# A change to a kernel

A Trainium2 kernel in raw Bass. Each change is traced through the code before it is run; then its result is given, and at the end why.

## The inputs

From the reference program:

~~~python
kernel_name = 'mk_adj_resnorm_d4_adj_r2_a13b54'
~~~

The reference program's inputs, by name, type and shape:

~~~text
x: float32 [4096, 128]
adj: float32 [4096, 4096]
L0_gnn_t: float32 [1]
L0_gnn_alpha: float32 [1]
L0_gnn_W: float32 [128, 128]
L0_gnn_b: float32 [128]
L1_gnn_W_msg: float32 [128, 128]
L1_gnn_b_msg: float32 [128]
L1_gnn_W_ih: float32 [384, 128]
L1_gnn_W_hh: float32 [384, 128]
L1_gnn_b_ih: float32 [384]
L1_gnn_b_hh: float32 [384]
L2_gnn_weight: float32 [128, 128]
L2_gnn_att_src: float32 [1, 4, 32]
L2_gnn_att_dst: float32 [1, 4, 32]
L2_gnn_bias: float32 [128]
L3_gnn_W: float32 [128, 128]
L3_gnn_B: float32 [128]
L3_gnn_mu: float32 [1]
L3_gnn_sigma: float32 [1]
~~~

## The kernel

This version passes the check below. Parts that the changes do not touch are left out, as marked.

~~~python
import concourse.bass as bass
from concourse import mybir
from contextlib import ExitStack
P = 128
N = 4096
F = 128
NT = N // P
CH = 512
NCH = N // CH
TPC = CH // P
TPB = 4
NBLK = NT // TPB
BW = TPB * CH
RING = 4
HEADS = 4
FO = F // HEADS
NTAU = 4
KEPT = NBLK // 2
EPS = 1e-5
CUTOFF = 0.5
TINY = 2.0 ** -60
W0T, WMT, WIT, WHT, W2T, W2N, W3N, WEND = 0, 128, 256, 640, 1024, 1152, 1280, 1408
C_BM, C_BI, C_BH, C_AD, C_AS, C_DG, CEND = 0, 1, 4, 7, 8, 9, 41
R_B0, R_B2, R_B3, R_AL, R_MU, R_SG, REND = 0, 128, 256, 384, 385, 386, 387
LN_EXP = "natural_log_exp_and_others"
HEAD_ORDER = (3, 2, 1, 0)
MASKED = 3
LATE = NT - TPC
HALF = 2
ODD = NT // 2
EXTRA = (8, 14, 20, 26)
MOVED = EXTRA[1::2]
PLAIN = ((0, NT, 6), (4, NT, 6), (2, NT, 30))
FRESH = (0, 2, 6)
STORED = (1, 3, 5, 7, 4)
EARLY = 4
NF = len(FRESH)
NS = len(STORED)
NM = NCH * NF
PER_L0, PER_L1, PER_L2, PER_L3 = 23, 21, 15, 18
# ... lines 41 to 47 stand in the diff
    return sum(1 + half_masked(i) for i in range(nt + 1))
def squares_before(nt):
    return masked_squares(nt - 1) if nt > 0 else -sum(1 + half_masked(i) for i in range(nt, 0))
class Order:
    def __init__(self, eng, sem):
        self.eng, self.sem, self.base, self.k = eng, sem, 0, 0
    def step(self, ins):
        ins.then_inc(self.sem, 1)
        self.k += 1
    def settle(self):
        self.eng.wait_ge(self.sem, self.base + self.k)
    def enter(self, c, first, per):
        self.start, self.per = self.base + self.k, per
        self.base, self.k = self.start + (c - first) * per, 0
    def leave(self, iterations):
        assert self.k == self.per, (self.k, self.per)
        self.base, self.k = self.start + iterations * self.per, 0
def gnn_layers_kernel(nc, adjT, adj, x_nat, x_T, wpack, cpack, rpack, out):
    fp32 = mybir.dt.float32
    ALU = mybir.AluOpType
    ACT = mybir.ActivationFunctionType
    ctx = ExitStack()
    with ctx:
        def sb(name, shape):
            return ctx.enter_context(nc.sbuf_tensor(name, shape, fp32))
        def sem(name):
            return ctx.enter_context(nc.semaphore(name))
        xa = sb("xa", [P, N])
        xb = sb("xb", [P, N])
        xt = sb("xt", [P, N])
        gat = sb("gat", [P, N])
        ring = sb("ring", [P, RING, TPB, CH])
# ... lines 80 to 83 left out
        inv = work[:, :].rearrange("p (s w) -> p s w", s=NBLK)
# ... lines 85 to 144 left out
        ps = ctx.enter_context(nc.psum_tensor("ps", [P, 8, CH], fp32))
        bank = [ps[:, i, :] for i in range(8)]
        rowacc = ps[:, 4:8, :].rearrange("p a q -> p (a q)")
# ... lines 148 to 163 left out
        def with_logits(t0, t1, last):
            pair = ps[:, 6:8, 0:2 * (F + 2 * HEADS)] if last else ps[:, 1:3, 0:2 * (F + 2 * HEADS)]
# ... lines 166 to 168 left out
        def fresh(m):
            return ring[:, m % RING, :, :].rearrange("p t q -> p (t q)")
# ... lines 171 to 186 left out
        s_wp, s_cp, s_rp, s_xt, s_xt_rest = (sem("in_" + n) for n in ("weights", "columns", "rows", "xT", "xT_rest"))
        x_parts = (0, N // 8, N // 4, N // 2, N)
        s_xa = [sem(f"in_x_{i}") for i in range(RING)]
        blk_in = [sem(f"block_in_{s}") for s in range(RING)]
        s_ident, s_ones, s_bc_ps, s_bc, s_att, s_wd_ps, s_wd, s_consts, s_dt, s_dy0, s_dy1, s_dsig, s_sdg = (
            sem(n) for n in ("ident", "ones", "rows_spread", "rows_kept", "att_masked", "wd_product", "wd_kept",
                             "consts", "diag_cut", "diag_seed", "diag_inverse", "diag_s", "diag_kept"))
        dve_order, act_order = sem("dve_order"), sem("act_order")
        l0_mult, l0_sum, l0_fold, l0_acc_taken, l0_deg, l0_proj, l0_var, l0_seed, l0_norm, l0_tr, \
            l0_xt_kept, l0_x_kept = (sem("l0_" + n) for n in (
                "block_multiplied", "block_summed", "rows_folded", "acc_taken", "degree", "projected",
                "variance", "rstd_seed", "normed", "transposed", "xT_kept", "x_kept"))
        kp_cut, kp_seed, kp_inv, kp_s = (sem("kept_" + n) for n in ("cut", "seed", "inverse", "s"))
        kp_out = [sem(f"kept_stored_{j}") for j in range(KEPT)]
        kp_in = [sem(f"kept_loaded_{j}") for j in range(NS)]
        l1_mult, l1_acc_taken, l1_msg_ps, l1_msg, l1_rz, l1_n_ps, l1_gates, l1_npre, l1_n, l1_pre, l1_pre_tr, l1_var, \
            l1_seed, l1_norm, l1_tr, l1_xt, l1_xt_kept, l1_x_kept, l1_g_ps, l1_exps, l1_g = (
                sem("l1_" + n) for n in (
                    "block_multiplied", "acc_taken", "message_product", "message", "rz_products", "n_products", "gates",
                    "n_argument", "n", "residual", "residual_transposed", "variance", "rstd_seed", "normed",
                    "transposed", "xT_staged", "xT_kept", "x_kept", "g_products", "exps", "g_kept"))
        l2_d, l2_vnext, l2_v, l2_tau, l2_sq_g, l2_low, l2_mult, l2_acc_taken, l2_tail_tr, l2_var, l2_seed, l2_rstd, \
            l2_norm, l2_tr, l2_xt, l2_x_kept, l2_h_ps, l2_h = (sem("l2_" + n) for n in (
                "d_spread", "v_next", "v_live", "tau", "squared_pool", "low_complete", "tile_multiplied",
                "acc_taken", "tail_transposed", "variance", "rstd_seed", "rstd", "normed", "transposed",
                "xT_staged", "x_kept", "h_product", "h_kept"))
        l2_den_read, l2_den_taken, l2_low_taken, l2_consts, l2_a_sq, l2_c_sq, l2_den_tr, l2_rden = (
            sem("l2_" + n) for n in ("denominators_read", "denominators_taken", "low_taken", "constants", "a_squared", "c_squared",
                                     "denominators_transposed", "denominators_inverted"))
        s_sel = sem("selections")
        l2_ready, l2_late = sem("l2_first_constants"), sem("l2_late_constants")
        l2_v_tr, l2_v_rows, l2_v_out, l2_v_in = (
            sem("l2_v_" + n) for n in ("transposed", "rows_kept", "stored", "loaded"))
        s_w0x = sem("first_weight_scaled")
# ... lines 221 to 226 stand in the diff
            sem("l3_" + n) for n in ("cut", "seed", "inverse", "s", "block_multiplied", "acc_taken", "transposed",
                                     "variance", "rstd_seed", "normed", "stored"))
        def block_loaded(eng, layer, c, b):
            eng.wait_ge(blk_in[b % RING], 16 * (NBLK // RING * (layer * NCH + c) + b // RING + 1))
        block = ctx.enter_context(nc.Block())
        @block.sync
        def _(sp):
            def load(src, c, b):
                sp.dma_start(ring[:, b % RING, :, :].rearrange("p t q -> p (t q)"),
                             src[bass.ds(c * NBLK + b, 1)].rearrange("a p w -> (a p) w")).then_inc(blk_in[b % RING], 16)
            for b in range(RING):
                q = slice(x_parts[b], x_parts[b + 1])
                sp.dma_start(xa[:, q], x_nat[:, q]).then_inc(s_xa[b], 16)
                load(adjT, 0, b)
            sp.dma_start(wp[:, :], wpack).then_inc(s_wp, 16)
            def summed(c, b):
                if b in (2, 3, 5):
                    sp.wait_ge(l0_sum_g, 2 * c + (2 if b == 5 else 1))
                elif b == 0:
                    sp.wait_ge(l0_copied, c + 1)
                else:
                    sp.wait_ge(l0_sum, 4 * c + {1: 1, 4: 2, 6: 3, 7: 4}[b])
                if b == EARLY:
                    sp.wait_ge(e_cut, c + 1)
            for k in range(RING, NCH * NBLK + RING):
                sp.wait_ge(l0_mult, k - RING + 1)
                summed((k - RING) // NBLK, (k - RING) % NBLK)
                load(adjT, k // NBLK % NCH, k % NBLK)
                if k == RING + 1:
                    sp.dma_start(xt[:, 0:2 * CH], x_T[:, 0:2 * CH]).then_inc(s_xt, 16)
            def layer1(c, b):
                if b % 2:
                    sp.wait_ge(kp_cut, c * NBLK + (b - RING + 1))
                sp.wait_ge(l1_mult, c * NBLK + (b - RING + 1))
                load(adjT, c, b)
            for b in range(RING, NBLK):
                layer1(0, b)
            with sp.Fori(1, NCH) as c:
                for b in range(NBLK):
                    layer1(c, b)
            for b in range(RING):
                sp.wait_ge(l1_mult, NCH * NBLK - RING + b + 1)
                if b % 2:
                    sp.wait_ge(kp_cut, NCH * NBLK - RING + b + 1)
                load(adj, 0, b)
            def layer2(c, b):
                sp.wait_ge(l2_mult, c * NT + (b - RING + 1) * TPB)
# ... lines 274 to 278 left out
            for b in range(RING, NBLK):
# ... lines 280 to 282 left out
            with sp.Fori(1, NCH - 1) as c:
                for b in range(NBLK):
                    layer2(c, b)
                    if b == RING:
                        load_v(c + 1)
            for b in range(NBLK):
                layer2(NCH - 1, b)
            def load_r(m):
                sp.dma_start(fresh(m), adjT[m // NF * NBLK + FRESH[m % NF]]).then_inc(blk_in[m % RING], 16)
            def load_s(c, b):
                sp.dma_start(inv[:, b, :], s_dram[c * NS + STORED.index(b)]).then_inc(kp_in[STORED.index(b)], 16)
            for m in range(RING - 1):
                sp.wait_ge(l2_mult, NCH * NT - (RING - 1 - m) * TPB)
# ... lines 296 to 305 left out
            load_r(RING - 1)
# ... lines 307 to 310 left out
            for c in range(NCH):
                for b in range(NBLK):
                    if b in FRESH:
                        m = c * NF + FRESH.index(b)
                        if m + RING < NM:
                            sp.wait_ge(l3_inv, m + 1)
                            load_r(m + RING)
# ... lines 318 to 329 left out
        def _(pool):
# ... lines 331 to 361 left out
            def square(c, first=False):
                for nt in range(NT):
                    k = 2 if half_masked(nt) else 3
                    pool.wait_ge(l2_tau, (c * NT + (nt + 1)) * HEADS)
# ... lines 366 to 369 left out
                    a = ring[:, nt // TPB % RING, nt % TPB, :]
# ... lines 371 to 378 left out
        def _(pe):
            mm = nc.tensor.matmul
            def transpose(dst, src_, done):
                for t in range(TPC):
                    last = nc.tensor.transpose(dst[:, t * P:(t + 1) * P], src_[:, t * P:(t + 1) * P], ident[:, :])
                last.then_inc(done, 1)
            def spread_rows():
                pe.wait_ge(s_rp, 16)
                pe.wait_ge(s_ones, 1)
                mm(bank[1][:, 0:REND], ones[0:1, :], rp[0:1, :], start=True, stop=True).then_inc(s_bc_ps, 1)
            def setup():
                pe.wait_ge(s_wp, 16)
                pe.wait_ge(s_att, 1)
                mm(bank[2], wp[:, W2N:W2N + F], attd[:, :, :].rearrange("p h m -> p (h m)"), start=True, stop=True)
                mm(bank[3][:, 0:2 * HEADS], wp[:, W2N:W2N + F], atts[:, :], start=True, stop=True).then_inc(s_wd_ps, 1)
                pe.wait_ge(s_ident, 2)
            def products(to, x, b, done):
                for t in range(TPB):
                    jt = b * TPB + t
                    last = mm(to, x[:, jt * P:(jt + 1) * P], ring[:, b % RING, t, :],
                              start=(jt == 0), stop=(jt == NT - 1))
                last.then_inc(done, 1)
            def l0_degree(c):
                pe.wait_ge(l0_fold, c + 1)
                for t in range(TPC):
                    last = mm(bank[2][:, t:t + 1], rows[:, t * P:(t + 1) * P], ones[:, 0:1], start=True, stop=True)
                last.then_inc(l0_deg, 1)
            def l0_project(c):
                if c == 0:
                    pe.wait_ge(s_xt, 16)
# ... lines 409 to 416 stand in the diff
                    mm(bank[1][:, q], agg2[:, q], wp[:, W0T:W0T + F], start=True, stop=False)
                    last = mm(bank[1][:, q], xt[:, c * CH + t * P:c * CH + (t + 1) * P], w0x, start=False, stop=True)
                last.then_inc(l0_proj, 1)
            def l0_transpose(c):
                pe.wait_ge(l0_norm, c + 1)
                transpose(bank[1], xb[:, c * CH:(c + 1) * CH], l0_tr)
            def l0_chunk(c, tail):
                for b in range(NBLK):
                    block_loaded(pe, 0, c, b)
                    if tail and b == 0 and c > 1:
                        pe.wait_ge(l0_acc_taken, c - 1)
                    if not tail and b < RING:
                        pe.wait_ge(s_xa[b], 16)
                    products(l0_acc(c), xa, b, l0_mult)
                    if not tail and b == RING + 1:
                        setup()
                    if tail and b == 0:
                        l0_project(c - 1)
                    if tail and b == 1:
                        l0_degree(c - 1)
                    if tail and b == 5:
                        l0_transpose(c - 1)
            spread_rows()
            l0_chunk(0, tail=False)
            pe.wait_ge(s_bc, 1)
            pe.wait_ge(s_wd, 2)
            l0_chunk(1, tail=True)
            for c in range(2, NCH):
                l0_chunk(c, tail=True)
            def l2_spread(c, h, to):
                mm(to, wd[:, h, :], xt[:, chunk(c)], start=True, stop=True).then_inc(l2_d, 1)
# ... lines 448 to 450 left out
            def l1_products(c, first):
                if not first:
                    pe.wait_ge(l1_g, c)
                pe.wait_ge(l1_msg, c + 1)
                for g in range(2):
                    mm(bank[2 + g], wp[:, WIT + g * F:WIT + (g + 1) * F], t0[:, :], start=True, stop=False)
                    last = mm(bank[2 + g], wp[:, WHT + g * F:WHT + (g + 1) * F], xt[:, chunk(c)],
# ... lines 458 to 460 left out
                mm(bank[5], wp[:, WHT + 2 * F:WHT + 3 * F], xt[:, chunk(c)], start=True, stop=True)\
# ... lines 462 to 468 left out
            def l1_attend(c):
# ... lines 470 to 472 left out
                for t in range(TPC):
                    last = mm(to[t // 2][:, t % 2 * wide:(t % 2 + 1) * wide],
                              xt[:, c * CH + t * P:c * CH + (t + 1) * P], w2s, start=True, stop=True)
                last.then_inc(l1_g_ps, 1)
            def l1_chunk(c, tail, first=False, first_tail=False):
                for b in range(NBLK):
# ... lines 479 to 481 left out
                    if first and b == NBLK - 1:
# ... lines 483 to 545 left out
                              start=True, stop=True)
                last.then_inc(l2_h_ps, 1)
            def l2_den(c, nt, tail):
                flags = dict(start=(nt == 0), stop=(nt == NT - 1))
                slot = nt % NTAU
                if tail and nt == 0:
                    pe.wait_ge(l2_den_taken, c)
                if not tail and nt == LATE:
                    pe.wait_ge(l2_late, 1)
                pe.wait_ge(l2_tau, (c * NT + (nt + 1)) * HEADS)
                for h in range(HALF):
                    if nt == 0:
                        mm(bank[5][h * FO:h * FO + 3, :], wd_z[:, h, :], tau[:, slot, h, :], **flags)
                    else:
                        mm(bank[5][h * FO:h * FO + 1, :], en[:, nt, h:h + 1], tau[:, slot, h, :], **flags)
                if nt in MOVED:
                    x = MOVED.index(nt)
                    mm(bank[5][0:3, :], wd_s[:, x, 0, :], tau[:, slot, HALF, :], **flags)
                    mm(bank[5][FO:FO + 3, :], wd_s[:, x, 1, :], tau[:, slot, MASKED, :], **flags)\
                        .then_inc(l2_den_read, 1)
                    return
                mm(bank[5][HALF * FO:HALF * FO + 2, :], wd_h[:, nt, :], tau[:, slot, HALF, :], **flags)
                mm(bank[5][MASKED * FO:MASKED * FO + 3, :], wd_m[:, nt, :], tau[:, slot, MASKED, :],
                   start=(nt == 0), stop=False).then_inc(l2_den_read, 1)
            def l2_low_sums(c, nt, tail):
                slot, a = nt % NTAU, ring[:, nt // TPB % RING, nt % TPB, :]
                g_m = gat[:, nt * P + MASKED * FO:nt * P + (MASKED + 1) * FO]
                flags = dict(start=(nt == 0), stop=(nt == NT - 1))
# ... lines 574 to 580 stand in the diff
                    pe.wait_ge(l2_a_sq, c * NT + (nt + 1))
                    mm(bank[7][FO:2 * FO, :], g_m, a_sq[slot][:, :], **flags)
                    mm(bank[7][2 * FO:3 * FO, :], neg_h[:, nt // 2 * FO:(nt // 2 + 1) * FO], tau2[:, slot, HALF, :],
                       start=False, stop=(nt == NT - 1))
                else:
                    pe.wait_ge(l2_a_sq, c * NT + (nt + 2))
                    mm(bank[7][FO:2 * FO, :], g_m, a_sq[slot][:, :], **flags)
                    after = nt + 1
                    mm(bank[7][2 * FO:3 * FO, :], gat[:, after * P + HALF * FO:after * P + (HALF + 1) * FO],
                       a_sq[after % NTAU][:, :], start=(nt == 0), stop=False)
                if nt in EXTRA:
                    x = EXTRA.index(nt)
                    mm(bank[7][2 * FO:3 * FO, :], wgx[:, 1, x, :], tau2[:, slot, HALF, :], start=False, stop=False)
                    mm(bank[7][3 * FO:4 * FO, :], gat[:, nt * P + HALF * FO:nt * P + (HALF + 1) * FO],
                       a_sq[slot][:, :], start=(x == 0), stop=(x == len(EXTRA) - 1))
                last = mm(bank[5][MASKED * FO:MASKED * FO + 3, :], wd_a[:, nt, :], a, start=False, stop=(nt == NT - 1))
                if nt == NT - 1:
                    last.then_inc(l2_low, 1)
            def l2_num(c, nt, tail):
                flags = dict(start=(nt == 0), stop=(nt == NT - 1))
                slot = nt % NTAU
                if tail and nt == 0:
                    pe.wait_ge(l2_acc_taken, c)
                pe.wait_ge(l2_sq_g, c * NT + (nt + 1))
                for h in range(HEADS):
                    if h == MASKED:
                        g = wg[:, nt * FO:(nt + 1) * FO]
                    elif h == HALF and nt in EXTRA:
                        g = wgx[:, 0, EXTRA.index(nt), :]
# ... lines 610 to 615 left out
            def l2_chunk(c, tail):
                for nt in range(NT):
# ... lines 618 to 627 left out
                    if tail and nt == 16:
                        l2_transpose(c - 1)
                    if tail and nt == 18:
                        l2_project(c - 1)
                    if not tail and nt == TPB:
                        l2_transpose_v()
            pe.wait_ge(l1_xt, NCH)
            pe.wait_ge(l2_ready, 1)
            pe.wait_ge(s_sel, 1)
            l2_chunk(0, tail=False)
            for c in range(1, NCH):
                l2_chunk(c, tail=True)
            l2_num(NCH - 1, NT - 1, True)
            def l3_transpose(c):
                pe.wait_ge(l3_acc_taken, c + 1)
                if c > 0:
                    pe.wait_ge(l3_norm, c)
                transpose(bank[7], agg, l3_tr)
            def l3_block(c, b):
                order = block_order(c)
                if b in FRESH:
                    pe.wait_ge(l3_s, c * NF + FRESH.index(b) + 1)
                else:
                    pe.wait_ge(kp_in[STORED.index(b)], 16 * (c + 1))
                for t in range(TPB):
                    jt = b * TPB + t
                    last = mm(sum_bank(c), xt[:, jt * P:(jt + 1) * P], inv[:, b, t * CH:(t + 1) * CH],
                              start=(b == order[0] and t == 0), stop=(b == order[-1] and t == TPB - 1))
# ... lines 656 to 662 stand in the diff
                    l2_tail_numerators(NCH - 1)
                if i == 3:
                    l2_transpose(NCH - 1)
                if i == 4:
                    l2_project(NCH - 1)
            def l3_last_block(b):
                order = block_order(NCH - 1)
                if b in FRESH:
                    pe.wait_ge(l3_s, (NCH - 1) * NF + FRESH.index(b) + 1)
                else:
                    pe.wait_ge(kp_in[STORED.index(b)], 16 * NCH)
                for i in range(2):
                    q = half(i)
                    for t in range(TPB):
                        jt = b * TPB + t
                        last = mm(half_sum(i)[:, q], xt[:, jt * P:(jt + 1) * P],
                                  inv[:, b, t * CH + q.start:t * CH + q.stop],
                                  start=(b == order[0] and t == 0), stop=(b == order[-1] and t == TPB - 1))
                    if b == order[-1]:
                        last.then_inc(half_mult, 1)
            def l3_last_transpose(i):
                pe.wait_ge(half_taken, i + 1)
                if i == 1:
                    pe.wait_ge(l3_norm, NCH - 1)
                for t in range(i * TPC // 2, (i + 1) * TPC // 2):
                    last = nc.tensor.transpose(half_bank(i)[:, t * P:(t + 1) * P], agg[:, t * P:(t + 1) * P], ident[:, :])
                last.then_inc(half_tr, 1)
            for c in range(1, NCH):
                for b in block_order(c):
                    if c == NCH - 1:
# ... lines 693 to 699 stand in the diff
        @block.scalar
        def _(act):
            o = Order(act, act_order)
            fn = nc.scalar.activation
            act.dma_start(rp[:, :], rpack).then_inc(s_rp, 16)
            act.dma_start(cp[:, :], cpack).then_inc(s_cp, 16)
            act.preload_act_table_set(LN_EXP)
            def l0_copy(c):
                block_loaded(act, 0, c, 0)
                if c > 0:
                    act.wait_ge(l0_sum, 4 * c)
                fn(rowacc, ring[:, 0, :, :].rearrange("p t q -> p (t q)"), ACT.Copy).then_inc(l0_copied, 1)
            act.wait_ge(s_bc_ps, 1)
            fn(bc[:, :], bank[1][:, 0:REND], ACT.Copy).then_inc(s_bc, 1)
            act.wait_ge(s_consts, 1)
            act.wait_ge(s_dt, 1)
            o.step(fn(dtmp[:, 1, :], dtmp[:, 0, :], ACT.Ln, bias=tinyc))
            o.settle()
            fn(dtmp[:, 1, :], dtmp[:, 1, :], ACT.Exp, scale=-1.0).then_inc(s_dy0, 1)
            act.wait_ge(s_dy1, 1)
            o.step(fn(dtmp[:, 1, :], dtmp[:, 1, :], ACT.Square, bias=rmu))
            o.settle()
            fn(dtmp[:, 1, :], dtmp[:, 1, :], ACT.Exp, scale=nk).then_inc(s_dsig, 1)
            l0_copy(0)
            act.wait_ge(s_wd_ps, 1)
# ... lines 725 to 731 stand in the diff
                o.settle()
                fn(y0[:, :], lg[:, :], ACT.Exp, scale=-0.5).then_inc(seed, 1)
            def l0_take(c, first=False):
                act.wait_ge(l0_mult, (c + 1) * NBLK)
                if not first:
                    act.wait_ge(l0_proj, c)
                fn(agg2[:, :], l0_acc(c), ACT.Copy, scale=bc[:, R_AL:R_AL + 1]).then_inc(l0_acc_taken, 1)
            def l0_rstd_seed(c):
                act.wait_ge(l0_var, c + 1)
                o.step(fn(lg[:, :], l0_ve, ACT.Ln))
                o.settle()
                o.step(fn(y0[:, :], lg[:, :], ACT.Exp, scale=-0.5))
                o.settle()
                fn(n1[:, :], y0[:, :], ACT.Square).then_inc(l0_seed, 1)
            def l0_normalise(c):
                act.wait_ge(l0_rstd, c + 1)
                for t in range(TPC):
                    last = fn(xb[:, c * CH + t * P:c * CH + (t + 1) * P], pre[:, t * P:(t + 1) * P], ACT.Identity,
                              scale=rs[:, t:t + 1], bias=nm[:, t:t + 1])
                last.then_inc(l0_norm, 1)
            def early_seed(c):
                act.wait_ge(e_cut, c + 1)
                if c > 0:
                    act.wait_ge(e_out, 16 * c)
                o.step(fn(ky_e, kr_e, ACT.Ln, bias=tinyc))
                o.settle()
                fn(ky_e, ky_e, ACT.Exp, scale=-1.0).then_inc(e_seed, 1)
            def early_sense(c):
                act.wait_ge(e_inv, c + 1)
                o.step(fn(ky_e, ky_e, ACT.Square, bias=rmu))
                o.settle()
                fn(ky_e, ky_e, ACT.Exp, scale=nk).then_inc(e_s, 1)
            def early_store(c):
                act.wait_ge(e_s, c + 1)
                act.dma_start(s_dram[c * NS + STORED.index(EARLY)], ky_e).then_inc(e_out, 16)
            def l0_keep_xt(c):
                act.wait_ge(l0_tr, c + 1)
                fn(xt[:, chunk(c)], bank[1], ACT.Copy).then_inc(l0_xt_kept, 1)
# ... lines 770 to 775 stand in the diff
                early_store(c - 1)
                l0_normalise(c - 1)
                l0_keep_xt(c - 1)
                early_seed(c)
            def kept_seed(c, j, fresh=False):
                act.wait_ge(kp_cut, c * NBLK + 2 * (j + 1))
                if not fresh:
                    act.wait_ge(kp_out[j], c * 16)
                o.step(fn(ky[:, j, :], kr[:, j, :], ACT.Ln, bias=tinyc))
                o.settle()
                fn(ky[:, j, :], ky[:, j, :], ACT.Exp, scale=-1.0).then_inc(kp_seed, 1)
            def kept_square(c, j):
                act.wait_ge(kp_inv, c * KEPT + (j + 1))
                o.step(fn(ky[:, j, :], ky[:, j, :], ACT.Square, bias=rmu))
            def kept_exp(c, j):
                o.settle()
                fn(ky[:, j, :], ky[:, j, :], ACT.Exp, scale=nk).then_inc(kp_s, 1)
            def kept_sense(c, j):
                kept_square(c, j)
                kept_exp(c, j)
            def kept_store(c, j):
                act.wait_ge(kp_s, c * KEPT + (j + 1))
                act.dma_start(s_dram[bass.ds(c * NS + j, 1)].rearrange("a p w -> (a p) w"), ky[:, j, :])\
                    .then_inc(kp_out[j], 16)
            def l2_exp(c, h, source, first=False):
                act.wait_ge(l2_d, c * HEADS + (h + 1))
                if h == 0 and not first:
                    act.wait_ge(l2_v, c * HEADS)
                fn(vnext[:, h, :], source, ACT.Exp, scale=0.8).then_inc(l2_vnext, 1)
# ... lines 805 to 815 left out
            def l1_keep_xt(c):
                act.wait_ge(l1_tr, c + 1)
                fn(xt[:, chunk(c)], bank[6], ACT.Copy).then_inc(l1_xt, 1)
            def l1_take(c):
                act.wait_ge(l1_mult, (c + 1) * NBLK)
                fn(agg[:, :], acc(c), ACT.Copy).then_inc(l1_acc_taken, 1)
# ... lines 822 to 835 left out
            def l2_late_constants():
                act.wait_ge(l1_g, NCH)
                act.wait_ge(l1_exps, 3 * NCH + 2)
                odd = gat[:, :].rearrange("p (t f) -> p t f", f=P)[:, LATE + 1:NT:2, HALF * FO:(HALF + 1) * FO]
                fn(wd_h[:, LATE:NT:2, 0:1], en[:, LATE:NT:2, HALF:HALF + 1], ACT.Copy)
                fn(wd_h[:, LATE + 1:NT:2, 1:2], en[:, LATE + 1:NT:2, HALF:HALF + 1], ACT.Copy, scale=-1.0)
                fn(wd_m[:, LATE:NT, 1:2], en[:, LATE:NT, MASKED:MASKED + 1], ACT.Copy, scale=-1.0)
                fn(wd_a[:, LATE:NT, 1:2], en[:, LATE:NT, MASKED:MASKED + 1], ACT.Copy)
                fn(wd_a[:, LATE + 1:NT:2, 2:3], en[:, LATE + 1:NT:2, HALF:HALF + 1], ACT.Copy)
                fn(neg_h.rearrange("p (t f) -> p t f", f=FO)[:, LATE // 2:, :], odd, ACT.Copy, scale=-1.0)\
# ... lines 846 to 869 left out
            kept_seed(0, 0, fresh=True)
# ... lines 871 to 874 left out
            kept_seed(0, 1, fresh=True)
            l0_keep_xt(NCH - 1)
            kept_sense(0, 0)
            kept_seed(0, 2, fresh=True)
# ... lines 879 to 881 left out
            kept_seed(0, 3, fresh=True)
# ... lines 883 to 898 left out
            def l2_live(c, first=False, begin=0, end=HEADS):
                for i, h in list(enumerate(HEAD_ORDER))[begin:end]:
                    if not first:
                        act.wait_ge(l2_tau, (c * NT - 1) * HEADS + (i + 1))
# ... lines 903 to 906 left out
                    fn(bank[h], vnext[:, h, :], ACT.Copy).then_inc(l2_v, 1)
            def l2_keep_v():
                act.wait_ge(l2_v_tr, 1)
                fn(stageT[:, 0:P], bank[6][:, 0:P], ACT.Copy).then_inc(l2_v_rows, 1)
                act.wait_ge(l2_v_rows, 1)
                act.dma_start(v_dram.rearrange("h (t p) -> (h t) p", p=P), stageT[:, 0:P]).then_inc(l2_v_out, 16)
            def l2_take(c):
                act.wait_ge(l2_low, c + 1)
                fn(agg2[:, :], bank[5], ACT.Copy).then_inc(l2_den_taken, 1)
                fn(low[:, :], bank[7], ACT.Copy).then_inc(l2_low_taken, 1)
            def l2_take_numerators(c):
                act.wait_ge(l2_mult, (c + 1) * NT)
                fn(agg[:, :], bank[4], ACT.Copy).then_inc(l2_acc_taken, 1)
# ... lines 920 to 932 left out
            def l2_keep_x(c):
                act.wait_ge(l2_norm, c + 1)
                fn(xb[:, chunk(c)], stage[:, :], ACT.Copy).then_inc(l2_x_kept, 1)
            def l2_keep_xt(c):
                act.wait_ge(l2_tr, c + 1)
                act.wait_ge(l2_v_out, 16)
                fn(stageT[:, :], bank[6], ACT.Copy).then_inc(l2_xt, 1)
            def l2_square_a(c, nt, first):
                if nt % TPB == 0:
                    block_loaded(act, 2, c, nt // TPB)
                if not (first and nt < NTAU):
                    act.wait_ge(l2_mult, c * NT + (nt - NTAU + 1))
                fn(a_sq[nt % NTAU][:, :], ring[:, nt // TPB % RING, nt % TPB, :], ACT.Square).then_inc(l2_a_sq, 1)
            def l2_square_masked(c, nt, first):
# ... lines 947 to 949 left out
                act.wait_ge(l2_tau, (c * NT + nt) * HEADS + 1)
                fn(tau2[:, slot, MASKED, :], tau[:, slot, MASKED, :], ACT.Square).then_inc(l2_c_sq, 1)
                if half_masked(nt):
                    act.wait_ge(l2_tau, (c * NT + nt) * HEADS + 2)
                    fn(tau2[:, slot, HALF, :], tau[:, slot, HALF, :], ACT.Square).then_inc(l2_c_sq, 1)
            def l2_chunk(c, tail, prepare, first=False):
                l2_square_a(c, 0, first)
                for nt in range(NT):
# ... lines 958 to 976 left out
                    if first and nt == TPB:
                        l2_keep_v()
                    if first and nt == 2 * TPB:
                        l2_late_constants()
            act.wait_ge(l1_g, NCH - 1)
# ... lines 982 to 993 left out
            def seed(m):
                c, y = m // NF, sensed(m)
                act.wait_ge(l3_cut, m + 1)
                if c > 0:
                    act.wait_ge(l3_mult, multiplied(c - 1, FRESH[m % NF]))
                o.step(fn(y, fresh(m), ACT.Ln, bias=tinyc))
                o.settle()
                fn(y, y, ACT.Exp, scale=-1.0).then_inc(l3_seed, 1)
            def sense(m):
                y = sensed(m)
                act.wait_ge(l3_inv, m + 1)
                o.step(fn(y, y, ACT.Square, bias=rmu))
                o.settle()
                fn(y, y, ACT.Exp, scale=nk).then_inc(l3_s, 1)
            def l3_take(c):
                act.wait_ge(l3_mult, (c + 1) * NBLK)
                fn(agg[:, :], sum_bank(c), ACT.Copy).then_inc(l3_acc_taken, 1)
            def l3_chunk(c, begin=0):
                for j in range(begin, NF):
                    m = c * NF + j
                    if c > 0 and j == NF - 2:
                        sense(m)
                        seed(m + 1)
                        continue
                    if m + 1 < NM:
                        seed(m + 1)
                    if c > 0 and j == NF - 1:
                        l2_rstd_seed(c - 1, l3_var, l3_rseed)
# ... lines 1022 to 1030 stand in the diff
            l2_normalise(NCH - 1)
            seed(2)
            l2_keep_x(NCH - 1)
            l2_keep_xt(NCH - 1)
            sense(1)
            l3_chunk(0, begin=2)
            for c in range(1, NCH):
                l3_chunk(c)
            def half_take(i):
                act.wait_ge(half_mult, i + 1)
                fn(agg[:, half(i)], half_sum(i)[:, half(i)], ACT.Copy).then_inc(half_taken, 1)
            def half_rstd_seed(i):
                act.wait_ge(half_var, i + 1)
                o.step(fn(half_of(i, lg), half_ve(i), ACT.Ln))
                o.settle()
                o.step(fn(half_of(i, y0), half_of(i, lg), ACT.Exp, scale=-0.5))
                o.settle()
                fn(half_of(i, n1), half_of(i, y0), ACT.Square).then_inc(half_seed, 1)
            half_take(0)
            half_take(1)
            half_rstd_seed(0)
            half_rstd_seed(1)
        @block.vector
        def _(dve):
            o = Order(dve, dve_order)
            v = nc.vector
            def step(ins):
                o.step(ins)
            def then(ins):
                o.step(ins)
                o.settle()
            def setup():
# ... lines 1063 to 1082 left out
                v.scalar_tensor_tensor(out=dtmp[:, 0, :], in0=dia, scalar=CUTOFF, in1=dia, op0=ALU.is_lt,
# ... lines 1084 to 1152 left out
            def l0_add(c, b, k):
# ... lines 1154 to 1158 left out
                to = total if b == NBLK - 1 else rowacc
                v.tensor_tensor(to, rowacc, ring[:, b % RING, :, :].rearrange("p t q -> p (t q)"), ALU.add)\
# ... lines 1161 to 1166 left out
            def early_cut(c):
                dve.wait_ge(l0_sum_g, 2 * (c + 1))
                a = ring[:, EARLY % RING, :, :].rearrange("p t q -> p (t q)")
                v.scalar_tensor_tensor(out=kr_e, in0=a, scalar=CUTOFF, in1=a, op0=ALU.is_lt, op1=ALU.mult)\
# ... lines 1171 to 1177 left out
            for c in range(NCH):
                l0_add(c, 1, 1)
                if c == 1:
                    for i in range(RING):
# ... lines 1182 to 1188 left out
                if c == 1:
                    dve.wait_ge(s_xt_rest, 16)
# ... lines 1191 to 1202 left out
            def l1_residual(c):
                dve.wait_ge(l1_n, c + 1)
                dve.wait_ge(l1_npre, c + 1)
                then(v.tensor_tensor(pre[:, :], xt[:, chunk(c)], t3[:, :], ALU.subtract))
                then(v.tensor_tensor(pre[:, :], pre[:, :], t2[:, :], ALU.mult))
                then(v.tensor_tensor(pre[:, :], pre[:, :], t3[:, :], ALU.add))
                v.tensor_tensor(pre[:, :], pre[:, :], xt[:, chunk(c)], ALU.add).then_inc(l1_pre, 1)
# ... lines 1210 to 1218 left out
            def l1_attend(c, final=False):
# ... lines 1220 to 1233 left out
                last.then_inc(l1_g, 1)
            def kept_cut(c, j, fresh=False):
                block_loaded(dve, 1, c, 2 * j + 1)
                if not fresh:
                    dve.wait_ge(kp_inv, c * KEPT + (j - KEPT + 1))
                a = ring[:, (2 * j + 1) % RING, :, :].rearrange("p t q -> p (t q)")
                v.scalar_tensor_tensor(out=kr[:, j, :], in0=a, scalar=CUTOFF, in1=a, op0=ALU.is_lt,
                                       op1=ALU.mult).then_inc(kp_cut, NBLK // KEPT)
# ... lines 1242 to 1283 left out
            kept_cut(0, 0, fresh=True)
# ... lines 1285 to 1287 left out
            kept_cut(0, 1, fresh=True)
            kept_refine(0, 0)
            kept_cut(0, 2, fresh=True)
            kept_refine(0, 1)
            kept_cut(0, 3, fresh=True)
# ... lines 1293 to 1337 left out
            def l2_keep_h(c):
                dve.wait_ge(l2_h_ps, c + 1)
                v.tensor_tensor(tiles(xt[:, chunk(c)]), tiles(bank[6]),
                                bc[:, R_B3:R_B3 + F].unsqueeze(1).broadcast_to([P, TPC, F]), ALU.add)\
                    .then_inc(l2_h, 1)
            def l2_chunk(c, tail, first=False, begin=0, end=NT):
                for nt in range(begin, end):
                    if nt % TPB == 0:
                        block_loaded(dve, 2, c, nt // TPB)
# ... lines 1347 to 1350 left out
                    a = ring[:, nt // TPB % RING, nt % TPB, :]
                    for i, h in enumerate(HEAD_ORDER):
# ... lines 1353 to 1358 left out
                        v.scalar_tensor_tensor(out=tau[:, nt % NTAU, h, :], in0=bank[h], scalar=wn[:, nt, h:h + 1],
                                               in1=a, op1=ALU.mult,
                                               op0=ALU.is_lt if h == MASKED or h == HALF and half_masked(nt)
                                               else ALU.max).then_inc(l2_tau, 1)
# ... lines 1363 to 1394 left out
                v.memset(wd_a[:, :, 0:1], 0.0).then_inc(l2_consts, 1)
                v.tensor_copy(wd_a[:, 0:LATE, 1:2], e_m).then_inc(l2_consts, 1)
                v.tensor_copy(wd_a[:, 1:LATE:2, 2:3], e_h).then_inc(l2_consts, 1)
                x, d = EXTRA[0], EXTRA[1] - EXTRA[0]
                e_x, w_x = en[:, x:LATE:d, HALF:HALF + 1], wn[:, x:LATE:d, HALF:HALF + 1]
                v.tensor_tensor(wd_h[:, x:LATE:d, 0:1], e_x, w_x, ALU.mult).then_inc(l2_consts, 1)
                v.tensor_scalar(wd_h[:, x:LATE:d, 1:2], e_x, -1.0, None, ALU.mult).then_inc(l2_consts, 1)
                v.tensor_copy(wd_a[:, x:LATE:d, 2:3], e_x).then_inc(l2_consts, 1)
                v.tensor_scalar(g_n[:, 0:LATE // 2, :], odd, -1.0, None, ALU.mult).then_inc(l2_consts, 1)
            def l2_weights():
                x, d = EXTRA[0], EXTRA[1] - EXTRA[0]
                g_x, w_x = heads[:, x:LATE:d, HALF * FO:(HALF + 1) * FO], wn[:, x:LATE:d, HALF:HALF + 1]
                v.tensor_tensor(g_m[:, 0:LATE, :], heads[:, 0:LATE, MASKED * FO:], w_m.broadcast_to([P, LATE, FO]),
                                ALU.mult).then_inc(l2_consts, 1)
                v.tensor_tensor(g_h[:, 0:LATE // 2, :], odd, w_h.broadcast_to([P, LATE // 2, FO]), ALU.mult)\
                    .then_inc(l2_consts, 1)
                v.tensor_tensor(wgx[:, 0, :, :], g_x, w_x.broadcast_to([P, len(EXTRA), FO]), ALU.mult)\
                    .then_inc(l2_consts, 1)
                v.tensor_scalar(wgx[:, 1, :, :], g_x, -1.0, None, ALU.mult).then_inc(l2_consts, 1)
                v.memset(bank[5], 0.0).then_inc(l2_ready, 1)
            l1_attend(NCH - 2)
            kept_refine(NCH - 1, 3)
            l2_columns()
            l1_argument(NCH - 1)
            l1_residual(NCH - 1)
            l1_variance(NCH - 1)
            l1_finish(NCH - 1)
            dve.wait_ge(l2_vnext, HEADS)
# ... lines 1423 to 1430 stand in the diff
                l2_chunk(c, tail=True)
            o.leave(NCH - 1)
# ... lines 1433 to 1439 stand in the diff
                dve.wait_ge(l3_seed, m + 1)
                then(v.tensor_tensor(r, r, y, ALU.mult))
                v.scalar_tensor_tensor(out=y, in0=r, scalar=2.0, in1=y, op0=ALU.subtract, op1=ALU.mult)\
                    .then_inc(l3_inv, 1)
            def l3_residual(c):
                dve.wait_ge(l3_tr, c + 1)
                for t in range(TPC):
                    q = slice(t * P, (t + 1) * P)
                    step(v.scalar_tensor_tensor(out=bank[7][:, q], in0=xt[:, c * CH + t * P:c * CH + (t + 1) * P],
                                                scalar=sdg[:, c * TPC + t:c * TPC + t + 1], in1=bank[7][:, q],
                                                op0=ALU.mult, op1=ALU.add))
                o.settle()
                dve.wait_ge(l2_x_kept, NCH)
                then(v.tensor_tensor(bank[7], bank[7], xb[:, c * CH:(c + 1) * CH], ALU.add))
                l2_variance(bank[7])
                o.settle()
                l2_aggregate(l3_var)
            def l3_finish(c):
                dve.wait_ge(l3_rseed, c + 1)
                then(shift())
                if c > 0:
                    dve.wait_ge(l3_stored, 16 * c)
                normalise(bank[7], l3_norm)
            cut(0)
            cut(1)
            cut(2)
            l2_invert(NCH - 1)
            refine(0)
# ... lines 1468 to 1485 left out
            def half_own():
                dve.wait_ge(l2_norm, NCH)
                for t in range(TPC):
                    q = slice((NCH - 1) * CH + t * P, (NCH - 1) * CH + (t + 1) * P)
                    at = (NCH - 1) * TPC + t
                    step(v.scalar_tensor_tensor(out=pre[:, t * P:(t + 1) * P], in0=xt[:, q], scalar=sdg[:, at:at + 1],
# ... lines 1492 to 1523 left out
_INS = ['adjT', 'adj', 'x_nat', 'x_T', 'wpack', 'cpack', 'rpack']
def kernel(**inputs):
# ... lines 1526 to 1531 left out
    six = adj.reshape(NCH, CH, NBLK, TPB, P)
    arrays = {
        'adjT': six.transpose(0, 2, 4, 3, 1).reshape(NCH * NBLK, P, BW),
        'adj': adj.reshape(NBLK, TPB, P, NCH, CH).transpose(3, 0, 2, 1, 4).reshape(NCH * NBLK, P, BW),
        'x_nat': x.reshape(NT, P, F).transpose(1, 0, 2).reshape(P, N),
        'x_T': x.T,
# ... lines 1538 to 1556 left out
~~~

## The check

Each version is built for the chip and then run in the instruction-level simulator with its race detector on. The run must end, and the outputs must be finite and agree with the reference within bounds. A version can fail by a data race, a semaphore race, a deadlock, NaN or inf, wrong values, a read of memory that it has not written, or a refusal by the build. The simulator fills memory that was never written with NaN and refuses most reads of bytes that still belong to an earlier tile.

## Change 1, to the kernel above

~~~diff
--- before.py
+++ after.py
@@ -41,7 +41,9 @@
 def half_masked(nt):
     return nt % 2 == 1 or nt % NT in EXTRA
 def block_order(c):
-    return (1, 3, 5, 4, 0, 2, 6, 7) if c == 0 else tuple(range(NBLK))
+    if c == 0:
+        return (1, 3, 5, 4, 0, 2, 7, 6)
+    return (1, 0, 3, 2, 4, 5, 6, 7) if c == 1 else tuple(range(NBLK))
 def multiplied(c, b):
     return c * NBLK + block_order(c).index(b) + 1
 def masked_squares(nt):
@@ -221,6 +223,7 @@
         l0_copied, l0_sum_g, l0_added, l0_half, l0_rstd = (
             sem("l0_" + n) for n in ("block_copied", "blocks_summed_pool", "pool_sum_added", "rows_half", "rstd"))
         e_cut, e_seed, e_inv, e_s, e_out = (sem("early_" + n) for n in ("cut", "seed", "inverse", "s", "stored"))
+        l3_staged = sem("l3_block_staged")
         half_mult, half_taken, half_tr, half_var, half_seed, half_norm = (
             sem("l3_half_" + n) for n in ("multiplied", "taken", "transposed", "variance", "seed", "normalised"))
         l3_cut, l3_seed, l3_inv, l3_s, l3_mult, l3_acc_taken, l3_tr, l3_var, l3_rseed, l3_norm, l3_stored = (
@@ -409,8 +412,8 @@
                     pe.wait_ge(s_w0x, 1)
                 else:
                     pe.wait_ge(l0_xt_kept, c)
-                if c == 2:
-                    pe.wait_ge(s_xt_rest, 16)
+                if c >= 2:
+                    pe.wait_ge(s_xt_rest, 16 * (c - 1))
                 pe.wait_ge(l0_acc_taken, c + 1)
                 for t in range(TPC):
                     q = slice(t * P, (t + 1) * P)
@@ -574,7 +577,7 @@
                 if tail and nt == 0:
                     pe.wait_ge(l2_low_taken, c)
                 elif nt == 0:
-                    pe.wait_ge(l2_ready, 2)
+                    pe.wait_ge(l1_g, NCH)
                 pe.wait_ge(l2_c_sq, c * masked_squares(NT - 1) + masked_squares(nt))
                 mm(bank[7][0:FO, :], g_m, tau2[:, slot, MASKED, :], **flags)
                 if nt % 2:
@@ -656,7 +659,7 @@
                 last.then_inc(l3_mult, 1)
             l2_tail_low(NCH - 1)
             for i, b in enumerate(block_order(0)):
-                if i == NBLK - 1:
+                if b == NBLK - 1:
                     pe.wait_ge(l2_h, NCH)
                 l3_block(0, b)
                 if i == 0:
@@ -693,7 +696,7 @@
                         l3_last_block(b)
                     else:
                         l3_block(c, b)
-                    if b == 1:
+                    if block_order(c).index(b) == 1:
                         l3_transpose(c - 1)
             l3_last_transpose(0)
             l3_last_transpose(1)
@@ -725,7 +728,8 @@
             fn(wd[:, :, :].rearrange("p h m -> p (h m)"), bank[2], ACT.Copy).then_inc(s_wd, 1)
             fn(ws, bank[3][:, 0:2 * HEADS], ACT.Copy).then_inc(s_wd, 1)
             fn(w0x, wp[:, W0T:W0T + F], ACT.Copy, scale=oma).then_inc(s_w0x, 1)
-            act.dma_start(xt[:, 2 * CH:], x_T[:, 2 * CH:]).then_inc(s_xt_rest, 16)
+            def l0_load_xt(c):
+                act.dma_start(xt[:, c * CH:(c + 1) * CH], x_T[:, c * CH:(c + 1) * CH]).then_inc(s_xt_rest, 16)
             def rstd_seed(c, var, seed):
                 act.wait_ge(var, c + 1)
                 o.step(fn(lg[:, :], ve[:, :], ACT.Ln))
@@ -770,6 +774,8 @@
             early_seed(0)
             for c in range(1, NCH):
                 l0_take(c - 1, first=c == 1)
+                if c < NCH - 1:
+                    l0_load_xt(c + 1)
                 l0_copy(c)
                 early_sense(c - 1)
                 l0_rstd_seed(c - 1)
@@ -1022,9 +1028,14 @@
                     sense(m)
                     if c > 0 and j == 0:
                         l3_take(c - 1)
+            def stage_block():
+                act.wait_ge(l2_tau, NCH * NT * HEADS)
+                act.wait_ge(blk_in[0], 16 * (3 * NCH * NBLK // RING + 1))
+                fn(ps[:, 0:TPB, :].rearrange("p t q -> p (t q)"), fresh(0), ACT.Copy).then_inc(l3_staged, 1)
+            stage_block()
             l2_take(NCH - 1)
+            seed(0)
             l2_take_numerators(NCH - 1)
-            seed(0)
             seed(1)
             sense(0)
             l2_rstd_seed(NCH - 1)
@@ -1423,8 +1434,6 @@
             l2_weights()
             l2_chunk(0, tail=False, first=True, end=2)
             l1_attend(NCH - 1, final=True)
-            dve.wait_ge(l1_g, NCH)
-            v.memset(bank[7], 0.0).then_inc(l2_ready, 1)
             l2_chunk(0, tail=False, first=True, begin=2)
             with dve.Fori(1, NCH) as c:
                 o.enter(c, 1, PER_L2)
@@ -1433,7 +1442,11 @@
             def cut(m):
                 dve.wait_ge(blk_in[m % RING], 16 * (3 * NCH * NBLK // RING + m // RING + 1))
                 r = fresh(m)
-                v.scalar_tensor_tensor(out=r, in0=r, scalar=CUTOFF, in1=r, op0=ALU.is_lt, op1=ALU.mult)\
+                a = r
+                if m == 0:
+                    dve.wait_ge(l3_staged, 1)
+                    a = ps[:, 0:TPB, :].rearrange("p t q -> p (t q)")
+                v.scalar_tensor_tensor(out=r, in0=a, scalar=CUTOFF, in1=r, op0=ALU.is_lt, op1=ALU.mult)\
                     .then_inc(l3_cut, 1)
             def refine(m):
                 r, y = fresh(m), sensed(m)
~~~

### Trace

1. The hunks, in order.
 - `block_order`: chunk 0 becomes (1,3,5,4,0,2,7,6), chunk 1 becomes (1,0,3,2,4,5,6,7). This feeds `multiplied`, the start/stop flags and the waits on `l3_mult`.
 - A new semaphore, `l3_staged`.
 - `l0_project`: the wait on `s_xt_rest` becomes `16 * (c - 1)` for c >= 2.
 - `l2_low_sums`: the first wait becomes `l1_g` at NCH instead of `l2_ready` at 2 (bank 7).
 - PE, layer 3 chunk 0: the `l2_h` wait is keyed on b == 7. In later chunks `l3_transpose` is keyed on position 1.
 - ACT: one DMA of `xt[:, 2*CH:]` becomes `l0_load_xt(c)`, called in the layer 0 loop.
 - ACT: `stage_block` copies `fresh(0)` to PSUM banks 0 to 3; `seed(0)` moves ahead of `l2_take_numerators`.
 - DVE: the memset of bank 7 and its `l2_ready` increment go.
 - DVE: `cut(0)` reads its comparison operand from PSUM.

2. Block order, chunk 0. Block 7 multiplies `xt` tiles 28 to 31, which are the last chunk written by `l2_keep_h`. The `l2_h` wait therefore belongs to b == 7, now i == 6. `l2_project(NCH - 1)` runs at i == 4, before it. Block 6 at i == 7 reads tiles 24 to 27, and the PE has already passed the wait. Start is on block 1 and stop on block 6, both taken from `order`. This closes.

3. Does the ACT side stall on the new positions? `seed(3)` waits for `multiplied(0, 0)` = 5, `seed(4)` for 6, and `seed(5)` for `multiplied(0, 6)` = 8. Position 7 of chunk 0 needs `l3_s` at 3, from `sense(2)`, which precedes `seed(5)` on ACT. `seed(6)` waits for `multiplied(1, 0)` = 10, and chunk 1's block 0 needs `l3_s` at 4, from `sense(3)`, again earlier. `l3_transpose(0)` follows position 1 and needs `l3_take(0)`, which waits for 8. No cycle appears among these. The stored-block reload is left out.

4. Bank 7 without the memset. At nt = 0 the product into rows 0:FO has start=True, and so does the one into FO:2*FO. In the `else` arm, 2*FO:3*FO has `start=(nt == 0)`. Rows 3*FO:4*FO start at nt = 8 with x == 0. FO is 32, so these are four separate quadrants, each cleared by its own start; the Trainium skill's PSUM page gives the zero region as the bank by the quadrants written. Every row is written before `l2_take` reads it. The `l1_g` wait at NCH = 8 keeps the PE behind the last DVE read of the logits pair. `l2_ready` now stops at 1, and the printed wait `pe.wait_ge(l2_ready, 1)` still holds. This closes.

5. The `xt` loads. Chunks 0 and 1 still come through `s_xt`. For c = 1 to 6, ACT runs `l0_take(c - 1)` and then `l0_load_xt(c + 1)`, so chunks 2 to 7 are loaded once each. Six DMAs of 16 total 96 on `s_xt_rest`. `l0_project(2)` waits for 16 and `l0_project(7)` for 96. The totals match, and each column is loaded before it is named.

6. Can a wait be met by the wrong DMA? All six DMAs increment one semaphore, and `l0_load_xt` holds no wait on the previous one. Trace the wait for 32 in `l0_project(3)`.
 - It guards chunk 3, whose DMA is issued at ACT's c = 2.
 - Chunk 4 is issued at c = 3, after `l0_take(2)`, which waits for `l0_mult` at 24 and `l0_proj` at 2. `l0_project(1)` has no `s_xt_rest` wait, so those increments say nothing of chunk 3.
 - Chunk 5 is issued at c = 4, after `l0_take(3)`, which waits for `l0_proj` at 3. That follows `l0_project(2)`, whose wait is only for 16.

 The DVE's printed wait, under c == 1, is also for 16. It may well order chunk 2 before chunk 3, but the DVE prints no wait for 32.

7. `l0_project(3)` runs at b == 0 of PE chunk 4, and its wait for 32 comes before its `l0_acc_taken` wait at 4. With chunk 2 landed (16), the other 16 could be a mixture of increments from chunks 3 and 4 if both were in flight. The Trainium skill's DMA page says that completion is not FIFO per issuing engine, and that two DMAs in flight sharing one semaphore let a wait pass before the earlier has landed. Could another chain order them? The intervening ACT work, `early_sense`, `l0_rstd_seed`, `l0_normalise`, `l0_keep_xt` and `early_seed`, waits on other semaphores, none of them `s_xt_rest` itself. The early store counts on `e_out`. The same shape recurs for 48, 64 and 80. This suspicion stays open as a fault.

8. The surrounding code shows the contrast: `s_xa` has one semaphore per part, `blk_in` one per ring slot, and `early_seed` waits for `16 * c` before the next store is issued. The removed form had a single DMA on `s_xt_rest`, so 16 was exact. The wait guards `xt[:, c * CH ...]`, which the PE reads after it.

9. `stage_block`. `l2_tau` counts 8 * 32 * 4 = 1024, so banks 0 to 3 have had their last DVE read as v. `blk_in[0]` at 16 * 49 = 784 is the value `cut(0)` uses. ACT may write fp32 PSUM over four banks, as `l0_copy` does. `cut(0)` waits for `l3_staged`, takes one PSUM and one SBUF tensor input, and writes `r` after ACT has read it. All legal.

10. Is `cut(0)`'s read of banks 0 to 3 ordered with the first products of `l3_block(0, 1)`? Those go to `sum_bank(0)`, which is left out, as is `l2_tail_low`. This stays undecided and carries some risk of a bank conflict, later in the run than step 7.

11. `seed(0)` ahead of `l2_take_numerators` waits for `l3_cut` at 1. `cut(0)` needs only its load and `l3_staged`, both earlier. No cycle shows.

12. Weighing. Steps 2 to 5, 9 and 11 hold. Step 10 cannot be settled. Step 7 is met first, in layer 0: several DMAs add to `s_xt_rest`, and the PE waits on intermediate counts. Large time gaps may keep the values right in practice, but if the order is not enforced, a race detector should report the semaphore. The forecast is a semaphore race on `s_xt_rest`.

Verdict before the run: it fails with a semaphore race (chance of passing: 14 in 100).

### Result

The version passed the check. It also gave the right result on a Trainium2 chip.

## Why change 1 passed

A near version failed with a data race:

~~~text
RaceCondition: Single-core race (core 0)
READ(xt) without proper synchronization with prior op WRITE(xt) which is DVE instruction #1808, but this READ is only synchronized with DVE instructions through #1804.
Prior Instruction I-10548 : DVE TensorTensor wait:S[l2_h_product]>=8 out=[dt.float32@xt_set+3584:[[4096, 128], [1, 512]]] in=[dt.float32@ps_set+3072:[[4096, 128], [1, 512]], dt.float32@bc_set+256:[[387, 128], [0, 4], [1, 128]]] op=AluOpType.add  update:S[l2_h_kept]++1
[cut]
~~~

From that version to this one:

~~~diff
--- before.py
+++ after.py
@@ -660,5 +660,5 @@
             l2_tail_low(NCH - 1)
             for i, b in enumerate(block_order(0)):
-                if i == NBLK - 1:
+                if b == NBLK - 1:
                     pe.wait_ge(l2_h, NCH)
                 l3_block(0, b)
~~~

The place that could break is the read of the last `xt` chunk in layer 3. With the order `(1, 3, 5, 4, 0, 2, 7, 6)`, block 7 sits at i == 6. `l3_block(0, 7)` reads tiles 28 to 31, columns 3584 to 4095, which `l2_keep_h` writes last. The line `if b == NBLK - 1:` puts `pe.wait_ge(l2_h, NCH)` directly before that block.

The near version kept `if i == NBLK - 1:`, so the wait came at i == 7, one block late. Its message names the write: a DVE add at `xt_set+3584` that waits on `l2_h_product` >= 8 and increments `l2_h_kept`. The reader was ordered only through #1804, short of #1808. The reader is not printed; it is likely block 7's matmul. In the kernel before the change block 7 stood last, so i and b named the same trip. The rule comes from code and message: the wait must precede the block that reads the chunk.

The shared `s_xt_rest` drew no report. An increment that a wait did not count is safe when it is ordered after the wait or after the increments that the wait counted; the printed lines show the second here: before it issues the next load, ACT waits in `early_seed` on `e_out` for a store that it queued behind the load. On the chip one right result shows only that this run met no early read.

The trace in hindsight. Step 12's forecast, built on step 7, went wrong. Chunks 3, 4 and 5 cannot all be outstanding at the wait for 32: the printed wait on `e_out` in `early_seed` excludes it. Step 12's "a race detector should report the semaphore" rests on loads that nothing orders, and these are ordered. The run disagrees.

The printed code did show a long lead: chunk 3 is issued at ACT's c = 2, while `l0_project(3)` runs in PE chunk 4, after block loads of a further chunk. That lead is no ordering by itself; no run that provokes a stale read on the chip is shown.

Step 2 was right and closed the very fault the near version had. Step 10's worry about banks 0 to 3 drew no report; `sum_bank` is not printed, so its ordering is not shown.

To carry over. When a block order is permuted, re-key every wait tied to a position to the block whose data it guards. When several DMAs of one queue share a semaphore, look for a wait that orders each before the next is issued, such as one on a store queued behind it on the same engines.
